# A change to a kernel

A Trainium2 kernel in raw Bass. Each change is traced through the code before it is run; then its result is given, and at the end why.

## The inputs

From the reference program:

~~~python
kernel_name = 'mk_conv_seq_d4_conv_nhwc768_r2_ee526c'
~~~

The reference program's inputs, by name, type and shape:

~~~text
x: float32 [2, 64, 64, 384]
L0_conv_w1: float32 [2, 8, 48, 48]
L0_conv_b1: float32 [2, 8, 48]
L0_conv_w2: float32 [2, 8, 48, 48]
L0_conv_b2: float32 [2, 8, 48]
L1_conv_ln1_g: float32 [384]
L1_conv_ln1_b: float32 [384]
L1_conv_ln2_g: float32 [384]
L1_conv_ln2_b: float32 [384]
L1_conv_w1: float32 [2, 8, 48, 48]
L1_conv_b1: float32 [2, 8, 48]
L1_conv_w2: float32 [2, 8, 48, 48]
L1_conv_b2: float32 [2, 8, 48]
L1_conv_mlp_w1: float32 [384, 1536]
L1_conv_mlp_b1: float32 [1536]
L1_conv_mlp_w2: float32 [1536, 384]
L1_conv_mlp_b2: float32 [384]
L2_conv_w1r: float32 [48, 48]
L2_conv_w1i: float32 [48, 48]
L2_conv_b1: float32 [48, 2]
L2_conv_w2r: float32 [48, 48]
L2_conv_w2i: float32 [48, 48]
L2_conv_b2: float32 [48, 2]
L3_conv_w1: float32 [8, 48, 48, 2]
L3_conv_b1: float32 [8, 48, 2]
L3_conv_w2: float32 [8, 48, 48, 2]
L3_conv_b2: float32 [8, 48, 2]
~~~

## The kernel

This version passes the check below. Parts that the changes do not touch are left out, as marked.

~~~python
from contextlib import ExitStack
import concourse.bass as bass
from concourse import mybir
# ... lines 4 to 9 stand in the diff
PAIR = 2 * BLOCK
PAIRS = CHANNELS // PAIR
ROWPAIRS = SIDE * SIDE // P
CHUNK = 4
CHUNKS = ROWPAIRS // CHUNK
HALF = SIDE // 2
HIDDEN = 4 * CHANNELS
# ... lines 17 to 22 stand in the diff
LN_EPS = 1e-5
(C_D1, C_ID, C_D2, C_D2A, C_D2B, C_D5, C_D5A, C_D5B, C_D6) = [P * n for n in range(9)]
C_D5P, C_D5P0, C_SIGN = 9 * P, 11 * P, 13 * P
C_COLS = 13 * P + 3
W_COLS = P + PAIR + 1
class Layer:
    def __init__(self, index, kh, forward, inverse, act, shrink, norm, chain_base):
        self.index, self.kh = index, kh
        self.forward, self.inverse = forward, inverse
        self.act, self.shrink, self.norm = act, shrink, norm
# ... lines 33 to 45 left out
        self.units = index * 2 * PAIRS
        self.chain = chain_base
        self.n = len(self.groups)
def iterate(engine, count, body, peel_first):
    if peel_first:
        body(0, False)
    with engine.Fori(1 if peel_first else 0, count - 1) as i:
        body(i, False)
    body(count - 1, True)
def wait_past(engine, semaphore, value):
    if not isinstance(value, int) or value > 0:
        engine.wait_ge(semaphore, value)
def make_layers():
    layers, base = [], 0
    for index, (kh, fwd, inv, act, shrink, norm) in enumerate([
            (SIDE, 1.0, 1.0 / (SIDE * SIDE), ACT.Relu, True, False),
            (HALF, 1.0 / SIDE, 1.0 / SIDE, ACT.Gelu, False, True),
            (SIDE, 1.0 / SIDE, 1.0 / SIDE, ACT.Relu, True, False),
            (SIDE, 1.0 / SIDE, 1.0 / SIDE, ACT.Relu, True, False)]):
        layers.append(Layer(index, kh, fwd, inv, act, shrink, norm, base))
        base += 2 * PAIRS * layers[-1].n
    return layers
def build(nc, x, consts, spectral, ln1, cols, w1, w2, b2, out):
    layers = make_layers()
# ... lines 70 to 100 stand in the diff
        mv2 = sb("mv2", [P, 2, 4, 2])
        rstd2 = sb("rstd2", [P, 2, 4])
# ... lines 103 to 118 stand in the diff
        w_loaded, w_ready = sem("w_loaded"), sem("w_ready")
        f1_done, t_done, f2_done, m1_done = sem("f1_done"), sem("t_done"), sem("f2_done"), sem("m1_done")
        m2_done, f5_done, tt_done, f6_done = sem("m2_done"), sem("f5_done"), sem("tt_done"), sem("f6_done")
# ... lines 122 to 139 stand in the diff
            return a.rearrange("b (n j p) c -> p (b n) j c", p=P, j=4)[:, bass.ds(n, 1)].rearrange("p o j c -> p (o j) c")
        block = ctx.enter_context(nc.Block())
        @block.sync
        def _(sp):
            sp.dma_start(const[:, :], consts).then_inc(s_const, 16)
            def load_weights(L, i):
                sp.dma_start(wstage[:, :, :],
                             spectral[L.index].rearrange("(g k) p n -> p g k n", k=2)[:, bass.ds(i, 1)]
                             .rearrange("p o k n -> p (o k) n")).then_inc(w_loaded, 16)
# ... lines 149 to 179 stand in the diff
                def body(i, last):
                    for r in range(2):
                        sp.wait_ge(om_ready, 4 * (r + 1) + i * 8)
                        sp.dma_start(tile_view(after[2], 2 * i + r), om[:, r]).then_inc(m_stored[r], 16)
                        if not last:
                            sp.dma_start(xm[:, r], tile_view(after[1], 2 * i + (2 + r))).then_inc(m_loaded[r], 16)
# ... lines 186 to 203 stand in the diff
            pe.wait_ge(s_pad, 1)
# ... lines 205 to 220 stand in the diff
                step = 2 * L.n
                for t in range(L.n + 4):
                    k = t - 4
                    if 0 <= k < L.n:
                        pe.wait_ge(u_ready, done + k + 1 + i * step)
                        if k >= 1:
                            pe.wait_ge(v_ready, done + k + i * step)
                        for item, col, width, to, first, final in L.groups[k][4]:
                            mm = pe.matmul(ps[0:PAIR, F5_BANK, to:to + width], u[:, k % 2, item, :],
                                           basis(col, width), start=first, stop=final)
                        mm.then_inc(f5_done, 1)
                    k = t - 3
                    if 0 <= k < L.n:
                        pe.wait_ge(h_ready, 2 * (done + k + 1) + i * (2 * step))
                        for item in range(L.groups[k][3]):
                            for n in range(2):
                                for ri in range(2):
                                    to = item * PAIR + n * BLOCK
                                    mm = pe.matmul(ps[ri * SIDE:(ri + 1) * SIDE, M2_BANK, to:to + BLOCK],
# ... lines 240 to 242 left out
                        mm.then_inc(m2_done, 1)
                    k = t - 2
                    if 0 <= k < L.n:
                        pe.wait_ge(zf_ready, done + k + 1 + i * step)
                        if k == 0 and b == 0:
                            pe.wait_ge(w_ready, 5 * (PAIRS * L.index + 1) + i * 5)
                        width = len(L.groups[k][2]) * L.kh
                        for n in range(2):
                            mm = pe.matmul(ps[:, M1_BANK, n * 256:n * 256 + width], w[:, n, 0:P],
                                           zf[:, k % 2, n, 0:width], start=True, stop=True)
                        mm.then_inc(m1_done, 1)
                    k = t - 1
                    if 0 <= k < L.n:
# ... lines 256 to 258 left out
                        for m, (slot, col) in enumerate(L.groups[k][2]):
                            for n in range(2):
                                for ri in range(2):
                                    to = n * 256 + m * L.kh
                                    at = slot * PAIR + n * BLOCK
                                    mm = pe.matmul(ps[ri * SIDE:(ri + 1) * SIDE, F2_BANK, to:to + L.kh],
                                                   z[:, k % 2, at:at + SIDE],
                                                   basis(col + ri * SIDE, L.kh), start=True, stop=True)
                        mm.then_inc(f2_done, 1)
                    k = t
                    if k < L.n:
                        if k == 0:
                            pe.wait_ge(y_ready, CHUNKS * (L.units + b + 1) + i * (2 * CHUNKS))
                        s0, slots = L.groups[k][0:2]
                        for j in range(slots):
                            mm = pe.transpose(ps[:, T_BANK, j * PAIR:(j + 1) * PAIR],
                                              y[0:PAIR, s0 + j].rearrange("p a b -> p (a b)"),
                                              ident[0:PAIR, 0:PAIR])
                        mm.then_inc(t_done, 1)
            def post(L, b, i):
                pe.wait_ge(v_ready, L.chain + (b + 1) * L.n + i * (2 * L.n))
                base = CHUNKS * (L.units + b)
                for t in range(CHUNKS + 1):
                    k = t
                    if k < CHUNKS:
                        if k >= 2:
                            pe.wait_ge(vt_ready, base + k - 1 + i * (2 * CHUNKS))
                        for j in range(CHUNK):
                            r = 2 * (CHUNK * k + j)
                            mm = pe.transpose(ps[:, TT_BANKS[k % 2], j * PAIR:(j + 1) * PAIR],
                                              v[0:PAIR, r:r + 2].rearrange("p a b c -> p (a b c)"),
                                              ident[0:PAIR, 0:PAIR])
                        mm.then_inc(tt_done, 1)
                    k = t - 1
                    if k >= 0:
                        pe.wait_ge(vt_ready, base + k + 1 + i * (2 * CHUNKS))
                        if k >= 2:
# ... lines 296 to 303 stand in the diff
                    post(L, 0, i)
# ... lines 305 to 355 stand in the diff
                for k in range(CHUNKS):
                    act.wait_ge(f1_done, CHUNKS * (L.units + b) + k + 1 + i * (2 * CHUNKS))
                    r = 2 * CHUNK * k
                    act.activation(y[0:PAIR].rearrange("p k a r -> p r a k")[:, r:r + 2 * CHUNK],
                                   ps[0:PAIR, F1_BANKS[k % 2], :].rearrange("p (r a k) -> p r a k", a=2, k=HALF),
                                   ACT.Copy).then_inc(y_ready, 1)
            def chain(L, b, i):
                done = L.chain + b * L.n
                step = 2 * L.n
                for t in range(L.n + 4):
                    k = t - 4
                    if 0 <= k < L.n:
                        act.wait_ge(f5_done, done + k + 1 + i * step)
                        s0, slots = L.groups[k][0:2]
                        act.activation(v[0:PAIR].rearrange("p r a k -> p k a r")[:, s0:s0 + slots],
                                       ps[0:PAIR, F5_BANK, 0:slots * P].rearrange("p (k a r) -> p k a r", a=2, r=SIDE),
                                       ACT.Copy, scale=L.inverse).then_inc(v_ready, 1)
                    k = t - 2
                    if 0 <= k < L.n:
                        act.wait_ge(m1_done, done + k + 1 + i * step)
                        width = len(L.groups[k][2]) * L.kh
                        for n in range(2):
                            act.activation(h[:, k % 2, n, 0:width], ps[:, M1_BANK, n * 256:n * 256 + width],
                                           L.act, bias=w[:, n, W_COLS - 1:W_COLS]).then_inc(h_ready, 1)
                    k = t
                    if k < L.n:
# ... lines 382 to 425 stand in the diff
                for t in range(L.n + 4):
                    k = t - 3
                    if 0 <= k < L.n:
                        dve.wait_ge(m2_done, done + k + 1 + i * step)
                        n = L.groups[k][3] * PAIR
                        to = u[:, k % 2].rearrange("p a c -> p (a c)")[:, 0:n]
                        if L.shrink:
                            dve.tensor_scalar(clamp[:, k % 2, 0:n], ps[:, M2_BANK, 0:n], LAMBDA, -LAMBDA,
                                              ALU.min, ALU.max).then_inc(clamped, 1)
                            dve.wait_ge(clamped, shrunk + k + 1 + i * step)
                            dve.tensor_tensor(to, ps[:, M2_BANK, 0:n], clamp[:, k % 2, 0:n],
                                              ALU.subtract).then_inc(u_ready, 1)
                        else:
                            dve.tensor_copy(to, ps[:, M2_BANK, 0:n]).then_inc(u_ready, 1)
                    k = t - 1
                    if 0 <= k < L.n:
                        dve.wait_ge(f2_done, done + k + 1 + i * step)
                        n = len(L.groups[k][2]) * L.kh
# ... lines 444 to 449 stand in the diff
                    dve.wait_ge(sum_ready, b + 1 + i * 2)
                else:
                    dve.wait_ge(x_loaded[b], 16 * (PAIRS * L.index + 1) + i * 16)
                wait_past(dve, stored[b], 16 * PAIRS * L.index + i * 16)
                for t in range(CHUNKS + 1):
                    k = t
                    if k < CHUNKS:
                        dve.wait_ge(tt_done, base + k + 1 + i * (2 * CHUNKS))
                        dve.tensor_copy(vt[:, k % 2, :], ps[:, TT_BANKS[k % 2], 0:CHUNK * PAIR]).then_inc(vt_ready, 1)
                    k = t - 1
                    if k >= 0:
                        dve.wait_ge(f6_done, base + k + 1 + i * (2 * CHUNKS))
# ... lines 462 to 488 stand in the diff
                    dve.wait_ge(st2_done, 4 * (r + 1) + i * 8)
# ... lines 490 to 517 stand in the diff
            spectral_layer(layers[3])
        @block.gpsimd
        def _(pool):
# ... lines 521 to 526 stand in the diff
                real = C_SIGN + (1 if L.act == ACT.Gelu else 0)
                pool.tensor_tensor(w[:, :, 0:SIDE], wstage[:, :, 0:SIDE],
                                   const[:, C_SIGN:C_SIGN + 1].unsqueeze(1).to_broadcast([P, 2, SIDE]),
                                   ALU.mult).then_inc(w_ready, 1)
                pool.tensor_copy(w[:, :, SIDE:P], wstage[:, :, SIDE:P]).then_inc(w_ready, 1)
                pool.tensor_scalar(w[:, :, P:P + BLOCK], wstage[:, :, P:P + BLOCK], const[:, real:real + 1], None,
                                   ALU.mult).then_inc(w_ready, 1)
                imag = wstage[:, :, P + BLOCK:P + PAIR]
                if L.act == ACT.Gelu:
                    pool.tensor_scalar(w[:, :, P + BLOCK:P + PAIR], imag, const[:, C_SIGN + 2:C_SIGN + 3], None,
                                       ALU.mult).then_inc(w_ready, 1)
# ... lines 538 to 578 stand in the diff
                    pool.tensor_tensor(rstd2[:, r, :], mv2[:, r, :, 1], eps[:, 0:4], ALU.add).then_inc(rs2_step, 1)
                    pool.wait_ge(rs2_step, r + 1 + i * 2)
                    pool.tensor_tensor(rstd2[:, r, :], rstd2[:, r, :], power[:, 0:4], ALU.pow).then_inc(rstd2_ready, 1)
                    pool.wait_ge(xh_ready, 4 * (r + 1) + i * 8)
                    pool.tensor_tensor(xm[:, r], xm[:, r], b2row[:, :].unsqueeze(1).to_broadcast([P, 4, CHANNELS]),
                                       ALU.add).then_inc(skip_ready, 1)
                with pool.Fori(0, TILES // 2) as i:
# ... lines 586 to 593 stand in the diff
            spectral_layer(layers[3])
def host_constants():
    import numpy as np
    n, f = np.arange(SIDE), 2 * np.pi / SIDE
    half = np.arange(HALF)
# ... lines 599 to 623 left out
    for row in range(2):
        for to in range(2):
# ... lines 626 to 665 left out
~~~

## The check

Each version is built for the chip and then run in the instruction-level simulator with its race detector on. The run must end, and the outputs must be finite and agree with the reference within bounds. A version can fail by a data race, a semaphore race, a deadlock, NaN or inf, wrong values, a read of memory that it has not written, or a refusal by the build. The simulator fills memory that was never written with NaN and refuses most reads of bytes that still belong to an earlier tile. The race detector takes semaphore waits and drains, with what follows from them, as order. Queue order serves between TensorE's matmuls and transposes, except in the row-tile case below; on another engine it does not order a compute instruction's write after an earlier compute instruction's read, whatever the distance. It also counts as data races, when nothing orders them, two engines on one PSUM bank and 32-partition quadrant, reads included; two matmuls from different row tiles of one tiling mode into one bank and quadrant; and two Pool instructions in which different Q7 cores both read or both write the same 16 partitions, the cores being counted from each operand's start partition. A wait on an engine's compute instruction covers its earlier compute instructions. Most reads of SBUF or PSUM bytes last written under another tensor's name are refused, padding included.

## Change 1, to the kernel above

~~~diff
--- before.py
+++ after.py
@@ -4,6 +4,7 @@
 ALU = mybir.AluOpType
 ACT = mybir.ActivationFunctionType
 F32 = mybir.dt.float32
+F32R = mybir.dt.float32r
 P = 128
 BATCH, SIDE, CHANNELS = 2, 64, 384
 BLOCKS, BLOCK = 8, 48
@@ -17,6 +18,9 @@
 KC, HC = CHANNELS // P, HIDDEN // P
 TOKENS = 4 * P
 TILES = BATCH * SIDE * SIDE // TOKENS
+LAG = 2
+WPART = 2 * CHANNELS
+WPARTS = KC * HIDDEN // WPART
 LAMBDA = 0.01
 ONE_ROW = BLOCK
 ONE_GELU = 8.0
@@ -70,31 +74,18 @@
     with ExitStack() as ctx:
         def sb(name, shape):
             return ctx.enter_context(nc.sbuf_tensor(name, shape, F32))
+        def sbr(name, shape):
+            return ctx.enter_context(nc.sbuf_tensor(name, shape, F32R))
         def sem(name):
             return ctx.enter_context(nc.semaphore(name))
         after = [nc.dram_tensor(f"after_{n}", (BATCH, SIDE * SIDE, CHANNELS), F32).ap() for n in range(4)]
         layer_in = [x, after[0], after[2], after[3]]
         layer_out = [after[0], after[1], after[3], out]
         UNIT = ROWPAIRS * PAIR
-        xs = sb("xs", [P, 2, UNIT])
-        xn = sb("xn", [P, 2, UNIT])
-        res = sb("res", [P, 2, UNIT])
-        y = sb("y", [P, HALF, 2, SIDE])
-        z = sb("z", [P, 2, 4 * PAIR + 16])
-        zf = sb("zf", [P, 2, 2, 4 * SIDE])
-        h = sb("h", [P, 2, 2, 4 * SIDE])
-        clamp = sb("clamp", [P, 2, 4 * PAIR])
-        u = sb("u", [P, 2, 4, PAIR])
-        v = sb("v", [P, SIDE, 2, HALF])
-        vt = sb("vt", [P, 2, CHUNK * PAIR])
-        wstage = sb("wstage", [P, 2, W_COLS])
-        w = sb("w", [P, 2, W_COLS])
         const = sb("const", [P, C_COLS])
         lnrow = sb("lnrow", [P, 2, CHANNELS])
         b2row = sb("b2row", [P, CHANNELS])
         colp = sb("colp", [P, HC + 2 * KC])
-        w1s = sb("w1s", [P, KC, HIDDEN])
-        w2s = sb("w2s", [P, HC, CHANNELS])
         stat = sb("stat", [P, 2, 4, 6])
         mv = sb("mv", [P, BATCH * ROWPAIRS, 2])
         rstd = sb("rstd", [P, BATCH * ROWPAIRS])
@@ -103,16 +94,41 @@
         power = sb("power", [P, BATCH * ROWPAIRS])
         eps = sb("eps", [P, BATCH * ROWPAIRS])
         counts = sb("counts", [P, 4])
-        TILE = 4 * CHANNELS
-        xm = xs[:, 0, :].rearrange("p (r j c) -> p r j c", r=2, j=4)
-        xh = xs[:, 1, :].rearrange("p (r j c) -> p r j c", r=2, j=4)
-        g = xn[:, :, :].rearrange("p a (k t) -> p (a k) t", t=TOKENS)
-        om = res[:, 0, :].rearrange("p (r j c) -> p r j c", r=2, j=4)
-        mt = res[:, 1, :].rearrange("p (r k t) -> p r k t", r=2, k=KC)
+        w1h, w1l = sbr("w1h", [P, KC * HIDDEN]), sbr("w1l", [P, KC * HIDDEN])
+        w2h, w2l = sbr("w2h", [P, KC * HIDDEN]), sbr("w2l", [P, KC * HIDDEN])
+        with ExitStack() as scope:
+            def sb(name, shape):
+                return scope.enter_context(nc.sbuf_tensor(name, shape, F32))
+            xs = sb("xs", [P, 2, UNIT])
+            res = sb("res", [P, 2, UNIT])
+            y = sb("y", [P, HALF, 2, SIDE])
+            z = sb("z", [P, 2, 4 * PAIR + 16])
+            zf = sb("zf", [P, 2, 2, 4 * SIDE])
+            h = sb("h", [P, 2, 2, 4 * SIDE])
+            clamp = sb("clamp", [P, 2, 4 * PAIR])
+            u = sb("u", [P, 2, 4, PAIR])
+            v = sb("v", [P, SIDE, 2, HALF])
+            vt = sb("vt", [P, 2, CHUNK * PAIR])
+            wstage = sb("wstage", [P, 2, W_COLS])
+            w = sb("w", [P, 2, W_COLS])
+            st = sb("st", [P, BATCH * ROWPAIRS, PAIRS, 6])
+            with nc.sbuf_tensor("wraw", [P, WPART], F32) as wraw:
+                pass
+            xn = sb("xn", [P, UNIT])
+        with ExitStack() as scope:
+            def sb(name, shape, dtype=F32):
+                return scope.enter_context(nc.sbuf_tensor(name, shape, dtype))
+            xm = sb("xm", [P, 2, 4, CHANNELS])
+            xh = sb("xh", [P, 2, 4, CHANNELS])
+            om = sb("om", [P, 2, 4, CHANNELS])
+            mt = sb("mt", [P, KC, TOKENS])
+            mth, mtl = sb("mth", [P, 2, KC, TOKENS], F32R), sb("mtl", [P, 2, KC, TOKENS], F32R)
+            g = sb("g", [P, 2, TOKENS])
+            gh, gl = sb("gh", [P, 4, TOKENS], F32R), sb("gl", [P, 4, TOKENS], F32R)
         ps = ctx.enter_context(nc.psum_tensor("ps", [P, 8, 512], F32))
         T_BANK, F2_BANK, M1_BANK, M2_BANK, F5_BANK = range(5)
         F1_BANKS, TT_BANKS, F6_BANKS = (5, 6), (7, 0), (1, 2)
-        MM1_BANKS, MM2_BANKS = (3, 4), (5, 6)
+        TURN_BANKS, MM1_BANKS, MM2_BANKS = (6, 7), (4, 5), (0, 1, 2, 3)
         s_const, s_wts, s_pad = sem("s_const"), sem("s_wts"), sem("s_pad")
         x_loaded = [sem("x_loaded0"), sem("x_loaded1")]
         stored = [sem("stored0"), sem("stored1")]
@@ -122,18 +138,24 @@
         y_ready, z_ready, zf_ready, h_ready = sem("y_ready"), sem("z_ready"), sem("zf_ready"), sem("h_ready")
         clamped, u_ready, v_ready = sem("clamped"), sem("u_ready"), sem("v_ready")
         vt_ready, res_ready = sem("vt_ready"), sem("res_ready")
-        ln_step, xn_ready, sum_ready = sem("ln_step"), sem("xn_ready"), sem("sum_ready")
-        a_loaded = [sem("a_loaded0"), sem("a_loaded1")]
-        st_done, mv_step, mv_ready, rs_step, rstd_ready = sem("st_done"), sem("mv_step"), sem("mv_ready"), sem("rs_step"), sem("rstd_ready")
+        centred, ln_step, xn_ready, sum_ready = sem("centred"), sem("ln_step"), sem("xn_ready"), sem("sum_ready")
+        st_done, mv_ready, rs_step, rstd_ready = sem("st_done"), sem("mv_ready"), sem("rs_step"), sem("rstd_ready")
+        wpart_loaded, wpart_high, wpart_low = sem("wpart_loaded"), sem("wpart_high"), sem("wpart_low")
         m_loaded = [sem("m_loaded0"), sem("m_loaded1")]
         m_stored = [sem("m_stored0"), sem("m_stored1")]
         st2_done, mv2_ready, rs2_step, rstd2_ready = sem("st2_done"), sem("mv2_ready"), sem("rs2_step"), sem("rstd2_ready")
         xh_ready, skip_ready = sem("xh_ready"), sem("skip_ready")
-        mt_done, mt_ready, mm1_done, g_ready = sem("mt_done"), sem("mt_ready"), sem("mm1_done"), sem("g_ready")
+        turned, mt_ready, mt_high, mt_low = sem("turned"), sem("mt_ready"), sem("mt_high"), sem("mt_low")
+        mm1_done, g_ready, g_high, g_low = sem("mm1_done"), sem("g_ready"), sem("g_high"), sem("g_low")
         mm2_done, om_ready = sem("mm2_done"), sem("om_ready")
         def basis(col, width=P):
             return const[:, col:col + width]
+        def wpart(first, second, n):
+            m = n % WPARTS
+            return (first if n < WPARTS else second)[:, m * WPART:(m + 1) * WPART]
         ident = basis(C_ID)
+        CENTRE_AT, CENTRE_LATE = 4, 7
+        TURN_AT = 8
         def unit_view(a, b, i):
             return a[b].rearrange("(r p) c -> p r c", p=P)[:, :, bass.ds(i * PAIR, PAIR)]
         def tile_view(a, n):
@@ -149,31 +171,45 @@
             def load_unit(L, b, i):
                 sp.dma_start(xs[:, b, :].rearrange("p (r c) -> p r c", c=PAIR),
                              unit_view(layer_in[L.index], b, i)).then_inc(x_loaded[b], 16)
-            def spectral_layer(L):
-                load_weights(L, 0)
-                for b in range(BATCH):
-                    load_unit(L, b, 0)
-                def body(i, last):
-                    if not last:
+            def spectral_layer(L, loaded, following):
+                if not loaded:
+                    load_weights(L, 0)
+                    for b in range(BATCH):
+                        load_unit(L, b, 0)
+                if L.index == 0:
+                    split_loads()
+                def body(i, last):
+                    if not last or following:
                         sp.wait_ge(w_ready, 5 * (PAIRS * L.index + 1) + i * 5)
-                        load_weights(L, i + 1)
+                        load_weights(following if last else L, 0 if last else i + 1)
                     for b in range(BATCH):
                         sp.wait_ge(res_ready, CHUNKS * (L.units + b + 1) + i * (2 * CHUNKS))
                         sp.dma_start(unit_view(layer_out[L.index], b, i),
                                      res[:, b, :].rearrange("p (r c) -> p r c", c=PAIR)).then_inc(stored[b], 16)
                         if not last:
                             load_unit(L, b, i + 1)
-                iterate(sp, PAIRS, body, L.index == 0)
-                for b in range(BATCH):
-                    sp.wait_ge(stored[b], 16 * PAIRS * (L.index + 1))
-            def statistics_loads():
-                for r in range(2):
-                    sp.dma_start(xm[:, r], tile_view(after[0], r)).then_inc(a_loaded[r], 16)
-                with sp.Fori(0, TILES // 2 - 1) as i:
-                    for r in range(2):
-                        sp.wait_ge(st_done, 4 * (r + 1) + i * 8)
-                        sp.dma_start(xm[:, r], tile_view(after[0], 2 * i + (2 + r))).then_inc(a_loaded[r], 16)
-                sp.wait_ge(st_done, 4 * TILES)
+                        elif following:
+                            sp.wait_ge(stored[b], 16 * (PAIRS * (L.index + 1) if following.norm else PAIRS * L.index + 1))
+                            load_unit(following, b, 0)
+                iterate(sp, PAIRS, body, L.index <= 1)
+                if not following:
+                    for b in range(BATCH):
+                        sp.wait_ge(stored[b], 16 * PAIRS * (L.index + 1))
+            def split_loads():
+                sp.dma_start(lnrow[:, :, :], ln1.rearrange("a c -> (a c)").partition_broadcast(P)
+                             .rearrange("p (a c) -> p a c", a=2)).then_inc(s_wts, 16)
+                sp.dma_start(b2row[:, :], b2.partition_broadcast(P)).then_inc(s_wts, 16)
+                sp.dma_start(colp[:, :], cols).then_inc(s_wts, 16)
+                for n in range(2 * WPARTS):
+                    if n:
+                        sp.wait_ge(wpart_low, n)
+                    m = n % WPARTS
+                    if n < WPARTS:
+                        src = w1[m // 2 * P:(m // 2 + 1) * P, m % 2 * WPART:(m % 2 + 1) * WPART]
+                    else:
+                        src = w2[2 * m * P:2 * (m + 1) * P, :].rearrange("(k p) n -> p k n", p=P)
+                    dst = wraw[:, :] if n < WPARTS else wraw[:, :].rearrange("p (k n) -> p k n", k=2)
+                    sp.dma_start(dst, src).then_inc(wpart_loaded, 16)
             def token_mlp_moves():
                 for r in range(2):
                     sp.dma_start(xm[:, r], tile_view(after[1], r)).then_inc(m_loaded[r], 16)
@@ -186,18 +222,11 @@
                 iterate(sp, TILES // 2, body, True)
                 for r in range(2):
                     sp.wait_ge(m_stored[r], 16 * TILES // 2)
-            spectral_layer(layers[0])
-            statistics_loads()
-            sp.dma_start(lnrow[:, :, :], ln1.rearrange("a c -> (a c)").partition_broadcast(P)
-                         .rearrange("p (a c) -> p a c", a=2)).then_inc(s_wts, 16)
-            sp.dma_start(b2row[:, :], b2.partition_broadcast(P)).then_inc(s_wts, 16)
-            sp.dma_start(colp[:, :], cols).then_inc(s_wts, 16)
-            sp.dma_start(w1s[:, :, :], w1.rearrange("(k p) n -> p k n", p=P)).then_inc(s_wts, 16)
-            sp.dma_start(w2s[:, :, :], w2.rearrange("(k p) n -> p k n", p=P)).then_inc(s_wts, 16)
-            spectral_layer(layers[1])
+            spectral_layer(layers[0], False, layers[1])
+            spectral_layer(layers[1], True, None)
             token_mlp_moves()
-            spectral_layer(layers[2])
-            spectral_layer(layers[3])
+            spectral_layer(layers[2], False, layers[3])
+            spectral_layer(layers[3], True, None)
         @block.tensor
         def _(pe):
             pe.wait_ge(s_const, 16)
@@ -205,16 +234,17 @@
             def f1(L, b, i):
                 if L.norm:
                     pe.wait_ge(xn_ready, b + 1 + i * 2)
+                    src = xn
                 else:
                     pe.wait_ge(x_loaded[b], 16 * (PAIRS * L.index + 1) + i * 16)
-                src = xn if L.norm else xs
+                    src = xs[:, b]
                 for k in range(CHUNKS):
                     if k >= 2:
                         pe.wait_ge(y_ready, CHUNKS * (L.units + b) + k - 1 + i * (2 * CHUNKS))
                     for j in range(CHUNK):
                         r = CHUNK * k + j
                         mm = pe.matmul(ps[0:PAIR, F1_BANKS[k % 2], j * P:(j + 1) * P],
-                                       src[:, b, r * PAIR:(r + 1) * PAIR], basis(C_D1), start=True, stop=True)
+                                       src[:, r * PAIR:(r + 1) * PAIR], basis(C_D1), start=True, stop=True)
                     mm.then_inc(f1_done, 1)
             def chain(L, b, i):
                 done = L.chain + b * L.n
@@ -296,8 +326,9 @@
                             pe.wait_ge(res_ready, base + k - 1 + i * (2 * CHUNKS))
                         pe.matmul(ps[:, F6_BANKS[k % 2], 0:CHUNK * PAIR], basis(C_D6), vt[:, k % 2, :],
                                   start=True, stop=True).then_inc(f6_done, 1)
-            def spectral_layer(L):
-                f1(L, 0, 0)
+            def spectral_layer(L, started, following):
+                if not started:
+                    f1(L, 0, 0)
                 def body(i, last):
                     chain(L, 0, i)
                     f1(L, 1, i)
@@ -305,51 +336,61 @@
                     chain(L, 1, i)
                     if not last:
                         f1(L, 0, i + 1)
+                    elif following:
+                        f1(following, 0, 0)
                     post(L, 1, i)
-                iterate(pe, PAIRS, body, L.index == 0)
+                iterate(pe, PAIRS, body, L.index <= 1)
             def token_mlp():
                 def turn(r, i):
                     pe.wait_ge(xh_ready, 4 * (r + 1) + i * 8)
                     for k in range(KC):
+                        if k >= 2:
+                            pe.wait_ge(mt_ready, KC * r + k - 1 + i * (2 * KC))
                         for j in range(4):
-                            mm = pe.transpose(ps[:, k, j * P:(j + 1) * P], xh[:, r, j, k * P:(k + 1) * P], ident)
-                        mm.then_inc(mt_done, 1)
-                def first(r, i):
-                    pe.wait_ge(mt_ready, KC * (r + 1) + i * (2 * KC))
-                    for n in range(HC):
-                        if n >= 2:
-                            pe.wait_ge(g_ready, HC * r + n - 1 + i * (2 * HC))
-                        for k in range(KC):
-                            mm = pe.matmul(ps[:, MM1_BANKS[n % 2], :], w1s[:, k, n * P:(n + 1) * P], mt[:, r, k, :],
-                                           start=k == 0, stop=k == KC - 1)
-                        mm.then_inc(mm1_done, 1)
-                def second(r, i):
-                    pe.wait_ge(g_ready, HC * (r + 1) + i * (2 * HC))
+                            mm = pe.transpose(ps[:, TURN_BANKS[k % 2], j * P:(j + 1) * P],
+                                              xh[:, r, j, k * P:(k + 1) * P], ident)
+                        mm.then_inc(turned, 1)
+                def first(r, i, n):
+                    if n == 0:
+                        pe.wait_ge(mt_low, KC * (r + 1) + i * (2 * KC))
+                    if n >= 2:
+                        pe.wait_ge(g_ready, HC * r + n - 1 + i * (2 * HC))
+                    for k in range(KC):
+                        at = slice(k * HIDDEN + n * P, k * HIDDEN + (n + 1) * P)
+                        for m, (a, b) in enumerate([(w1h, mth), (w1h, mtl), (w1l, mth)]):
+                            mm = pe.matmul(ps[:, MM1_BANKS[n % 2], :], a[:, at], b[:, r, k, :],
+                                           start=k == 0 and m == 0, stop=k == KC - 1 and m == 2)
+                    mm.then_inc(mm1_done, 1)
+                def second(r, i, n):
+                    pe.wait_ge(g_low, HC * r + n + 1 + i * (2 * HC))
+                    if n == 0:
+                        wait_past(pe, om_ready, 4 * r + i * 8)
+                    at = slice(n * CHANNELS, (n + 1) * CHANNELS)
                     for j in range(4):
-                        if j >= 2:
-                            pe.wait_ge(om_ready, 4 * r + j - 1 + i * 8)
-                        elif j == 0:
-                            wait_past(pe, om_ready, 4 * r + i * 8)
-                        for n in range(HC):
-                            mm = pe.matmul(ps[:, MM2_BANKS[j % 2], 0:CHANNELS], g[:, n, j * P:(j + 1) * P], w2s[:, n, :],
-                                           start=n == 0, stop=n == HC - 1)
-                        mm.then_inc(mm2_done, 1)
-                def body(i, last):
-                    first(0, i)
-                    turn(1, i)
-                    second(0, i)
-                    first(1, i)
-                    if not last:
-                        turn(0, i + 1)
-                    second(1, i)
+                        part = slice(j * P, (j + 1) * P)
+                        for m, (a, b) in enumerate([(gh, w2h), (gh, w2l), (gl, w2h)]):
+                            mm = pe.matmul(ps[:, MM2_BANKS[j], 0:CHANNELS], a[:, n % 4, part], b[:, at],
+                                           start=n == 0 and m == 0, stop=n == HC - 1 and m == 2)
+                        if n == HC - 1:
+                            mm.then_inc(mm2_done, 1)
+                def tile(r, i, following):
+                    for t in range(HC + LAG):
+                        if t < HC:
+                            first(r, i, t)
+                        if t == TURN_AT and following:
+                            turn(*following)
+                        if t >= LAG:
+                            second(r, i, t - LAG)
+                def body(i, last):
+                    tile(0, i, (1, i))
+                    tile(1, i, None if last else (0, i + 1))
                 turn(0, 0)
                 iterate(pe, TILES // 2, body, True)
-            spectral_layer(layers[0])
-            spectral_layer(layers[1])
-            pe.wait_ge(s_wts, 80)
+            spectral_layer(layers[0], False, layers[1])
+            spectral_layer(layers[1], True, None)
             token_mlp()
-            spectral_layer(layers[2])
-            spectral_layer(layers[3])
+            spectral_layer(layers[2], False, layers[3])
+            spectral_layer(layers[3], True, None)
         @block.scalar
         def _(act):
             def f1(L, b, i):
@@ -382,44 +423,55 @@
                         act.wait_ge(t_done, done + k + 1 + i * step)
                         n = L.groups[k][1] * PAIR
                         act.activation(z[:, k % 2, 0:n], ps[:, T_BANK, 0:n], ACT.Copy).then_inc(z_ready, 1)
-            def spectral_layer(L):
-                f1(L, 0, 0)
+                    if L.index == 0 and b == 0 and isinstance(i, int) and i == 0 and t < 2 * WPARTS:
+                        act.wait_ge(wpart_loaded, 16 * (t + 1))
+                        act.activation(wpart(w1h, w2h, t), wraw[:, :], ACT.Copy).then_inc(wpart_high, 1)
+            def spectral_layer(L, started, following):
+                if not started:
+                    f1(L, 0, 0)
                 def body(i, last):
                     chain(L, 0, i)
                     f1(L, 1, i)
                     chain(L, 1, i)
                     if not last:
                         f1(L, 0, i + 1)
-                iterate(act, PAIRS, body, L.index == 0)
+                    elif following:
+                        f1(following, 0, 0)
+                iterate(act, PAIRS, body, L.index <= 1)
             def token_mlp():
                 def turn(r, i):
                     for k in range(KC):
-                        act.wait_ge(mt_done, KC * r + k + 1 + i * (2 * KC))
-                        act.activation(mt[:, r, k, :], ps[:, k, :], ACT.Identity, scale=colp[:, HC + k:HC + k + 1],
+                        act.wait_ge(turned, KC * r + k + 1 + i * (2 * KC))
+                        act.activation(mt[:, k, :], ps[:, TURN_BANKS[k % 2], :], ACT.Identity,
+                                       scale=colp[:, HC + k:HC + k + 1],
                                        bias=colp[:, HC + KC + k:HC + KC + k + 1]).then_inc(mt_ready, 1)
-                def first(r, i):
-                    for n in range(HC):
-                        act.wait_ge(mm1_done, HC * r + n + 1 + i * (2 * HC))
-                        act.activation(g[:, n, :], ps[:, MM1_BANKS[n % 2], :], ACT.Gelu,
-                                       bias=colp[:, n:n + 1]).then_inc(g_ready, 1)
-                def body(i, last):
-                    first(0, i)
-                    turn(1, i)
-                    first(1, i)
-                    if not last:
-                        turn(0, i + 1)
+                def first(r, i, n):
+                    act.wait_ge(mm1_done, HC * r + n + 1 + i * (2 * HC))
+                    wait_past(act, g_low, HC * r + n - 1 + i * (2 * HC))
+                    act.activation(g[:, n % 2, :], ps[:, MM1_BANKS[n % 2], :], ACT.Gelu,
+                                   bias=colp[:, n:n + 1]).then_inc(g_ready, 1)
+                    act.wait_ge(g_ready, HC * r + n + 1 + i * (2 * HC))
+                    act.activation(gh[:, n % 4, :], g[:, n % 2, :], ACT.Copy).then_inc(g_high, 1)
+                def tile(r, i, following):
+                    for t in range(HC):
+                        first(r, i, t)
+                        if t == TURN_AT and following:
+                            turn(*following)
+                def body(i, last):
+                    tile(0, i, (1, i))
+                    tile(1, i, None if last else (0, i + 1))
                 turn(0, 0)
                 iterate(act, TILES // 2, body, True)
-            spectral_layer(layers[0])
-            spectral_layer(layers[1])
-            act.wait_ge(s_wts, 80)
+            spectral_layer(layers[0], False, layers[1])
+            spectral_layer(layers[1], True, None)
+            act.wait_ge(s_wts, 48)
             token_mlp()
-            spectral_layer(layers[2])
-            spectral_layer(layers[3])
+            spectral_layer(layers[2], False, layers[3])
+            spectral_layer(layers[3], True, None)
         @block.vector
         def _(dve):
             dve.memset(z[:, :, :], 0.0).then_inc(s_pad, 1)
-            def chain(L, b, i):
+            def chain(L, b, i, extra):
                 done = L.chain + b * L.n
                 step = 2 * L.n
                 shrunk = done if L.index == 0 else done - 2 * PAIRS * layers[1].n
@@ -444,6 +496,29 @@
                         dve.tensor_scalar(zf[:, k % 2, :, 0:n],
                                           ps[:, F2_BANK, :].rearrange("p (n m) -> p n m", n=2)[:, :, 0:n],
                                           L.forward, None, ALU.mult).then_inc(zf_ready, 1)
+                    for work in extra.get(t, ()):
+                        work()
+            def split(n):
+                dve.wait_ge(wpart_high, n + 1)
+                dve.tensor_tensor(wpart(w1l, w2l, n), wraw[:, :], wpart(w1h, w2h, n),
+                                  ALU.subtract).then_inc(wpart_low, 1)
+            def aggregate(b):
+                dve.wait_ge(st_done, (2 * PAIRS - 1 + b) * ROWPAIRS)
+                for r in range(b * ROWPAIRS, (b + 1) * ROWPAIRS):
+                    dve.bn_aggr(mv[:, r, :], st[:, r].rearrange("p a b -> p (a b)")).then_inc(mv_ready, 1)
+            def centre(b, i):
+                dve.wait_ge(x_loaded[b], 16 * (PAIRS + 1) + i * 16)
+                if isinstance(i, int) and i == 0:
+                    dve.wait_ge(mv_ready, (b + 1) * ROWPAIRS)
+                    dve.wait_ge(rstd_ready, b + 1)
+                if b == 1 or not (isinstance(i, int) and i == 0):
+                    dve.wait_ge(f1_done, CHUNKS * (layers[1].units + b) + i * (2 * CHUNKS))
+                    dve.wait_ge(sum_ready, b + i * 2)
+                for r in range(ROWPAIRS):
+                    at, row = slice(r * PAIR, (r + 1) * PAIR), b * ROWPAIRS + r
+                    ins = dve.tensor_scalar(xn[:, at], xs[:, b, at], mv[:, row, 0:1], rstd[:, row:row + 1],
+                                            ALU.subtract, ALU.mult)
+                ins.then_inc(centred, 1)
             def post(L, b, i):
                 base = CHUNKS * (L.units + b)
                 if L.norm:
@@ -462,27 +537,31 @@
                         at = slice(k * CHUNK * PAIR, (k + 1) * CHUNK * PAIR)
                         dve.tensor_tensor(res[:, b, at], ps[:, F6_BANKS[k % 2], 0:CHUNK * PAIR], xs[:, b, at],
                                           ALU.add).then_inc(res_ready, 1)
+                if L.index == 0:
+                    for r in range(ROWPAIRS):
+                        if r % CHUNK == 0:
+                            dve.wait_ge(res_ready, base + r // CHUNK + 1 + i * (2 * CHUNKS))
+                        dve.bn_stats(st[:, b * ROWPAIRS + r, i if isinstance(i, int) else bass.ds(i, 1), :],
+                                     res[:, b, r * PAIR:(r + 1) * PAIR]).then_inc(st_done, 1)
             def spectral_layer(L):
                 def body(i, last):
-                    chain(L, 0, i)
+                    first, second = {}, {}
+                    if L.index == 0 and isinstance(i, int) and i == 0:
+                        first = {t: [lambda t=t: split(t)] for t in range(2 * WPARTS)}
+                    if L.index == 0 and last:
+                        second = {1: [lambda: aggregate(0)], CENTRE_LATE: [lambda: centre(0, 0)]}
+                    if L.norm:
+                        early = [lambda: aggregate(1)] if isinstance(i, int) and i == 0 else []
+                        first = {0: early, CENTRE_AT: [lambda: centre(1, i)]}
+                        if not last:
+                            second = {CENTRE_AT: [lambda: centre(0, i + 1)]}
+                    chain(L, 0, i, first)
                     post(L, 0, i)
-                    chain(L, 1, i)
+                    chain(L, 1, i, second)
                     post(L, 1, i)
-                iterate(dve, PAIRS, body, L.index == 0)
-            def statistics():
-                with dve.Fori(0, TILES // 2) as i:
-                    for r in range(2):
-                        dve.wait_ge(a_loaded[r], 16 + i * 16)
-                        for j in range(4):
-                            dve.bn_stats(stat[:, r, j, :], xm[:, r, j, :]).then_inc(st_done, 1)
-                        dve.wait_ge(st_done, 4 * (r + 1) + i * 8)
-                        dve.tensor_copy(counts[:, :], stat[:, r, :, 0])
-                        for j in range(4):
-                            dve.bn_aggr(mv2[:, r, j, :], stat[:, r, j, :]).then_inc(mv_step, 1)
-                        dve.wait_ge(mv_step, 4 * (r + 1) + i * 8)
-                        dve.tensor_copy(mv[:, bass.ds(i * 8 + 4 * r, 4), :], mv2[:, r]).then_inc(mv_ready, 1)
+                iterate(dve, PAIRS, body, L.index <= 1)
             def token_mlp():
-                def normalise(r, i):
+                def statistics(r, i):
                     dve.wait_ge(m_loaded[r], 16 + i * 16)
                     for j in range(4):
                         dve.bn_stats(stat[:, r, j, :], xm[:, r, j, :]).then_inc(st2_done, 1)
@@ -490,28 +569,49 @@
                     dve.tensor_copy(counts[:, :], stat[:, r, :, 0])
                     for j in range(4):
                         dve.bn_aggr(mv2[:, r, j, :], stat[:, r, j, :]).then_inc(mv2_ready, 1)
+                def normalise(r, i):
                     dve.wait_ge(mv2_ready, 4 * (r + 1) + i * 8)
                     dve.wait_ge(rstd2_ready, r + 1 + i * 2)
                     for j in range(4):
                         dve.tensor_scalar(xh[:, r, j, :], xm[:, r, j, :], mv2[:, r, j, 0:1], rstd2[:, r, j:j + 1],
                                           ALU.subtract, ALU.mult).then_inc(xh_ready, 1)
+                def split_input(r, i):
+                    for k in range(KC):
+                        dve.wait_ge(mt_ready, KC * r + k + 1 + i * (2 * KC))
+                        dve.tensor_copy(mth[:, r, k, :], mt[:, k, :]).then_inc(mt_high, 1)
+                        dve.wait_ge(mt_high, KC * r + k + 1 + i * (2 * KC))
+                        dve.tensor_tensor(mtl[:, r, k, :], mt[:, k, :], mth[:, r, k, :],
+                                          ALU.subtract).then_inc(mt_low, 1)
+                def split_hidden(r, i, n):
+                    dve.wait_ge(g_high, HC * r + n + 1 + i * (2 * HC))
+                    dve.tensor_tensor(gl[:, n % 4, :], g[:, n % 2, :], gh[:, n % 4, :],
+                                      ALU.subtract).then_inc(g_low, 1)
                 def results(r, i):
                     dve.wait_ge(skip_ready, r + 1 + i * 2)
                     wait_past(dve, m_stored[r], i * 16)
                     for j in range(4):
                         dve.wait_ge(mm2_done, 4 * r + j + 1 + i * 8)
-                        dve.tensor_tensor(om[:, r, j, :], ps[:, MM2_BANKS[j % 2], 0:CHANNELS], xm[:, r, j, :],
+                        dve.tensor_tensor(om[:, r, j, :], ps[:, MM2_BANKS[j], 0:CHANNELS], xm[:, r, j, :],
                                           ALU.add).then_inc(om_ready, 1)
-                def body(i, last):
-                    normalise(1, i)
-                    results(0, i)
-                    if not last:
-                        normalise(0, i + 1)
-                    results(1, i)
+                def tile(r, i, following):
+                    for t in range(HC):
+                        split_hidden(r, i, t)
+                        if following:
+                            if t == TURN_AT - 5:
+                                statistics(*following)
+                            if t == TURN_AT - 3:
+                                normalise(*following)
+                            if t == TURN_AT:
+                                split_input(*following)
+                    results(r, i)
+                def body(i, last):
+                    tile(0, i, (1, i))
+                    tile(1, i, None if last else (0, i + 1))
+                statistics(0, 0)
                 normalise(0, 0)
+                split_input(0, 0)
                 iterate(dve, TILES // 2, body, True)
             spectral_layer(layers[0])
-            statistics()
             spectral_layer(layers[1])
             token_mlp()
             spectral_layer(layers[2])
@@ -521,6 +621,7 @@
             pool.memset(power[:, :], -0.5).then_inc(rs_step, 1)
             pool.memset(eps[:, :], LN_EPS).then_inc(rs_step, 1)
             pool.wait_ge(s_const, 16)
+            pool.wait_ge(s_wts, 48)
             def weights(L, i):
                 pool.wait_ge(w_loaded, 16 * (PAIRS * L.index + 1) + i * 16)
                 wait_past(pool, m2_done, L.chain + i * (2 * L.n))
@@ -538,41 +639,36 @@
                 else:
                     pool.tensor_copy(w[:, :, P + BLOCK:P + PAIR], imag).then_inc(w_ready, 1)
                 pool.tensor_copy(w[:, :, W_COLS - 1:], wstage[:, :, W_COLS - 1:]).then_inc(w_ready, 1)
-            def layer_norm(b, i):
-                pool.wait_ge(x_loaded[b], 16 * (PAIRS + 1) + i * 16)
+            def gain_and_shift(b, i):
                 xv = xs[:, b, :].rearrange("p (r c) -> p r c", c=PAIR)
-                xo = xn[:, b, :].rearrange("p (r c) -> p r c", c=PAIR)
-                rows = slice(b * ROWPAIRS, (b + 1) * ROWPAIRS)
-                mean = mv[:, rows, 0:1].to_broadcast([P, ROWPAIRS, PAIR])
-                scale = rstd[:, rows].unsqueeze(2).to_broadcast([P, ROWPAIRS, PAIR])
+                xo = xn[:, :].rearrange("p (r c) -> p r c", c=PAIR)
                 gain = lnrow[:, 0:1, bass.ds(i * PAIR, PAIR)].to_broadcast([P, ROWPAIRS, PAIR])
                 shift = lnrow[:, 1:2, bass.ds(i * PAIR, PAIR)].to_broadcast([P, ROWPAIRS, PAIR])
-                at = 3 * b
-                pool.tensor_tensor(xo, xv, mean, ALU.subtract).then_inc(ln_step, 1)
-                pool.wait_ge(ln_step, at + 1 + i * 6)
-                pool.tensor_tensor(xo, xo, scale, ALU.mult).then_inc(ln_step, 1)
-                pool.wait_ge(ln_step, at + 2 + i * 6)
+                pool.wait_ge(centred, b + 1 + i * 2)
                 pool.tensor_tensor(xo, xo, gain, ALU.mult).then_inc(ln_step, 1)
-                pool.wait_ge(ln_step, at + 3 + i * 6)
+                pool.wait_ge(ln_step, b + 1 + i * 2)
                 pool.tensor_tensor(xo, xo, shift, ALU.add).then_inc(xn_ready, 1)
                 pool.wait_ge(xn_ready, b + 1 + i * 2)
                 pool.tensor_tensor(xv, xv, xo, ALU.add).then_inc(sum_ready, 1)
             def spectral_layer(L):
-                if L.norm:
-                    layer_norm(0, 0)
                 def body(i, last):
                     weights(L, i)
+                    if L.index == 0 and last:
+                        root(0)
+                        gain_and_shift(0, 0)
                     if L.norm:
-                        layer_norm(1, i)
+                        if isinstance(i, int) and i == 0:
+                            root(1)
+                        gain_and_shift(1, i)
                         if not last:
-                            layer_norm(0, i + 1)
-                iterate(pool, PAIRS, body, L.index == 0)
-            def root():
-                pool.wait_ge(mv_ready, TILES)
-                pool.tensor_tensor(rstd[:, :], mv[:, :, 1], eps[:, :], ALU.add).then_inc(rs_step, 1)
-                pool.wait_ge(rs_step, 3)
-                pool.tensor_tensor(rstd[:, :], rstd[:, :], power[:, :], ALU.pow).then_inc(rstd_ready, 1)
-                pool.wait_ge(rstd_ready, 1)
+                            gain_and_shift(0, i + 1)
+                iterate(pool, PAIRS, body, L.index <= 1)
+            def root(b):
+                at = slice(b * ROWPAIRS, (b + 1) * ROWPAIRS)
+                pool.wait_ge(mv_ready, (b + 1) * ROWPAIRS)
+                pool.tensor_tensor(rstd[:, at], mv[:, at, 1], eps[:, at], ALU.add).then_inc(rs_step, 1)
+                pool.wait_ge(rs_step, 3 + b)
+                pool.tensor_tensor(rstd[:, at], rstd[:, at], power[:, at], ALU.pow).then_inc(rstd_ready, 1)
             def token_mlp():
                 def root2(r, i):
                     pool.wait_ge(mv2_ready, 4 * (r + 1) + i * 8)
@@ -586,8 +682,6 @@
                     root2(0, i)
                     root2(1, i)
             spectral_layer(layers[0])
-            root()
-            pool.wait_ge(s_wts, 80)
             spectral_layer(layers[1])
             token_mlp()
             spectral_layer(layers[2])
~~~

### Trace

**Step 1. The diff in order.**
- Header: `F32R`, `LAG = 2`, `WPART = 768`, `WPARTS = 3*1536/768 = 6`.
- Allocation: `w1s/w2s` give way to four F32R arrays. Two sequential `ExitStack` scopes follow. The spectral one has `xs,res,y,z,zf,h,clamp,u,v,vt,wstage,w,st,xn`, with `wraw` under `xn`. The MLP one has `xm,xh,om,mt,mth,mtl,g,gh,gl`.
- PSUM: `TURN_BANKS`, `MM1_BANKS` and a four-bank `MM2_BANKS`.
- Semaphores: `centred`, `wpart_*`, `turned`, `mt_high/low`, `g_high/low`.
- SP: prefetch across layers, and `split_loads`.
- PE: prefetch of `f1`; a three-product MLP with lag.
- ACT: weight high parts and `gh`.
- DVE: `split`, `aggregate`, `centre`, `bn_stats` into `st`, the MLP splits.
- Pool: early `s_wts` wait, `gain_and_shift`, `root(b)`.

**Step 2. Does it fit?** UNIT = 32*96 = 3072, so 12288 bytes per half. Spectral scope: xs 24576, res 24576 (49152), y 16384 (65536), z 2*400*4 = 3200 (68736), zf 4096 (72832), h 4096 (76928), clamp 3072 (80000), u 3072 (83072), v 16384 (99456), vt 3072 (102528), wstage 1800, w 1800 (106128), st 6144 (112272), xn 12288 (124560). Outside: const 6668, lnrow 3072, b2row 1536, colp 72, stat 192, mv 512, rstd 256, mv2 64, rstd2 32, power 256, eps 256, counts 16, in all 12932. Weights: 4*18432 = 73728. The sum is 211220, against about 208 KiB as the Trainium skill's SBUF page counts the usable space. It leaves about 1,600 bytes; rounding a few tensors to 32 bytes costs about a hundred. It fits.

**Step 3. Weight splitting in layer 0.** SP loads part n after `wait_ge(wpart_low, n)`. ACT waits `16*(t+1)` and writes the high part; DVE waits `wpart_high, n+1` and subtracts. For n = 0: load, high, low = 1, then load 1. For n = 11: SP waits for 11. The first chain's weights and units were issued before `split_loads`, so no engine waits on a later SP transfer. All 12 parts need L.n + 4 >= 12; the groups are left out, though 32 slots at four per group would give at least 8. `wraw` is read last by DVE at n = 11, and that split follows ACT's read through `wpart_high`. `xn` over it is written much later by `centre(0,0)`, after DVE waits on its own later results (`res_ready`). That closes.

**Step 4. Statistics into layer 1.** `bn_stats` gives 64 counts per i. `aggregate(0)` waits for (8-1)*32 = 224 = 3*64+32, the b = 0 statistics of i = 3. `aggregate(1)` waits for 256. `centre(0,0)` at t = 7 needs `x_loaded[0]`; SP issues that load after res b = 0 and `stored[0]` >= 64. It also needs `rstd_ready` 1, which Pool's `root(0)` gives from mv_ready 32. No cycle. `centre(1,0)` waits for f1_done of unit 0 and `sum_ready` 1, so the single `xn` is free of PE and Pool. All 32 row slices are written before Pool reads them.

**Step 5. MLP hazards.** PE's queue is first(n), then second(n-2). ACT rewrites `gh[n%4]` after mm1_done n+1, which follows second(n-3), so second(n-4) has finished. `g[n%2]` waits for g_low n-1. Banks 4 and 5 are released by `g_ready`. MM2 banks 0 to 3 wait for `om_ready, 4*r + i*8`. Turn banks 6 and 7 use `mt_ready` at k = 2; from `turn(1,0)` on, earlier readers are covered by g_ready waits. For tile (1,i), `statistics` at t = 3 of tile (0,i) has its load already issued; for (0,i+1) the load follows results(0,i). Nothing stalls.

**Step 6. Which spectral bytes does the MLP scope overwrite?** From the same base: xm ends at 12288, xh 24576, om 36864, mt 43008, mth 55296, mtl 67584, g 71680, gh 79872, gl 88064. Spectral z occupies 65536 to 68736. Half 0 of z lies in `mtl`, with its pad, elements 384:400, at bytes 67072 to 67136. Half 1 starts at 67136, and its pad is at 68672 to 68736, inside `g`. The MLP writes all of `mtl` (both r, all k) and `g` (both halves). Before the change `xm`, `om` and the rest were views of xs, xn and res, which never touched z.

**Step 7. Does anything restore z for layer 2?** The single initialiser is `dve.memset(z[:, :, :], 0.0)` at the head of the DVE program, signalled once by `s_pad`. Later, ACT writes only `z[:, k % 2, 0:n]` with n = slots*96, at most 384. The columns from 384 to 400 are not written again by any printed line, and neither is anything repeated after `token_mlp()`.

**Step 8. Are those columns read?** PE takes `z[:, k % 2, at:at + SIDE]`, with at = slot*96 + n*48. For n = 1 in the last slot the range ends at slot*96 + 112, sixteen past that slot's end. With slot 3 it is 336 to 400, the pad exactly. With fewer slots, say one, it is 48 to 112, and columns 96 to 112 were not written by this group. At layer 2, k = 0, every byte of half 0 beyond n was last written as `mtl`; at k = 1 half 1 beyond n was last written as `g`. The line that wrote zeros under z's name has been superseded, so the read is refused even if the extra output rows would meet zero weights. The group table is left out, but the 16-element pad and whole-array memset fit this read whatever the last slot is.

**Step 9. Other aliased names in layer 2.** xs is reloaded whole; y is written whole on partitions 0:96, as it is read. zf and h are read at the width written. v is written per group before `post`. vt, w and wstage lie above 88064. Layer 2's loads follow `m_stored`, so the handover itself is ordered. Only z keeps state across the scope.

**Step 10. Weighing.** Layers 0 and 1 and the MLP show no fault, and space holds. The first F2 matmuls of layer 2 are forecast to read z's trailing columns, last written under `mtl`, on every schedule. Next in likelihood would be an unseen race or a build objection to the float32r operands; neither has a supporting line.

Verdict before the run: it reads memory that it has not written, or goes out of bounds (chance of passing: 5 in 100).

### Result

The version read memory that it had not written, or went out of bounds.

~~~text
RuntimeError: Attempt to read data for sbuf tensor z (id: 25) accessed memory that's potentially conflicting with
  - mtl (line 120, 
~~~

## Trying a fix

Steps 6 to 8 found this fault: the refused tensor is `z` (id 25), and `mtl` (line 120) is the conflicting name before the message is cut. A repair can keep the zeroed bytes of `z` away from the second scope; allocating `z` before both scopes preserves them.

~~~diff
--- before.py
+++ after.py
@@ -95,4 +95,5 @@
         eps = sb("eps", [P, BATCH * ROWPAIRS])
         counts = sb("counts", [P, 4])
+        z = sb("z", [P, 2, 4 * PAIR + 16])
         w1h, w1l = sbr("w1h", [P, KC * HIDDEN]), sbr("w1l", [P, KC * HIDDEN])
         w2h, w2l = sbr("w2h", [P, KC * HIDDEN]), sbr("w2l", [P, KC * HIDDEN])
@@ -103,5 +104,4 @@
             res = sb("res", [P, 2, UNIT])
             y = sb("y", [P, HALF, 2, SIDE])
-            z = sb("z", [P, 2, 4 * PAIR + 16])
             zf = sb("zf", [P, 2, 2, 4 * SIDE])
             h = sb("h", [P, 2, 2, 4 * SIDE])
~~~

No MLP tensor can now share bytes with `z`, so its memset survives. The spectral peak stays at 211220 bytes before rounding, and the MLP peak stays below it. The later spectral tensors move down 3200 bytes, so `gl` now lies over part of `v`; `v` is rewritten before it is read, and the semaphore chain through PE orders both handovers. The remaining risk is a fault in layers 2 and 3 that the refusal hid. Chance of passing: 85 in 100.

The patched version passed the check.

The run confirms the patched version in the simulator, and it was not run on a chip. The patch cures the fault: the zeros persist and no order is added. It gives up only the sharing of `z`'s 3200 bytes with the MLP scope. The forecast's "so `gl` now lies over part of `v`" misleads: `gl` already overlapped `v` from 83072 to 88064, counted from the scopes' common base. The tensors after `z` also "move down 3200 bytes" only when counted from that base: the base itself rises by 3200, so they keep their addresses, before rounding, and the MLP tensors move up. That `v` "is rewritten before it is read" rests on left-out groups.

## Why change 1 failed

The rule comes from the stated check: most reads of bytes last written under another tensor's name are refused, padding included. Before the change, the MLP buffers were views of `xs`, `xn` and `res`, so the single `memset` of `z` held through every layer.

A chip would read leftovers of `mtl`, and of `g` in half 1 from column 112 on. Whether the extra output rows meet zero weights rests on left-out lines, so harm there is unclear and not run.

The trace in hindsight. Steps 6 to 8 decided it: the overlay, the single memset and the 16-column overrun. Three details needed correction.

Step 8 calls 336 to 400 "the pad exactly"; the pad is 384 to 400, and the range only ends with it.

Step 8 also says "at k = 1 half 1 beyond n was last written as `g`". Half 1 starts at 67136 and `mtl` ends at 67584, so its columns below 112 lay in `mtl`. The words fail for a one-slot group and hold for two or more.

Step 3 says "no engine waits on a later SP transfer". Pool waits on `s_wts`, 48, before its first `weights`, and those three transfers are issued at the head of `split_loads`, after the first loads; ACT and DVE also follow the later `wraw` transfers. The `s_wts` transfers wait on nothing, so no deadlock follows.

The recounted space total, 211220 bytes, stands. The number of slots per group, in steps 3 and 8, rested on left-out lines. The patched version passes, which settles the doubts about space, float32r operands and races for the checker.

To carry over. When buffers move into scopes that share addresses, list every buffer of which any part was set only once, and check that each column read after the other scope has run either lies outside that scope's bytes or is written again under its own name, padding included.
